# A change to a kernel

A Trainium2 kernel in raw Bass. Each change is traced through the code before it is run; then its result is given, and at the end why.

## The inputs

The reference program's inputs, by name, type and shape:

~~~text
x: float32 [12500, 64]
src: int32 [212500]
dst: int32 [212500]
edge_type_4: int32 [212500]
edge_weight: float32 [212500]
L0_gnn_W: float32 [4, 64, 64]
L0_gnn_b: float32 [4, 64]
L0_gnn_w_ih: float32 [192, 64]
L0_gnn_w_hh: float32 [192, 64]
L0_gnn_b_ih: float32 [192]
L0_gnn_b_hh: float32 [192]
L1_gnn_W1a: float32 [64, 128]
L1_gnn_b1a: float32 [128]
L1_gnn_W1b: float32 [128, 128]
L1_gnn_b1b: float32 [128]
L1_gnn_W2a: float32 [128, 128]
L1_gnn_b2a: float32 [128]
L1_gnn_W2b: float32 [128, 64]
L1_gnn_b2b: float32 [64]
L2_gnn_W: float32 [64, 64]
L2_gnn_b: float32 [64]
L2_gnn_gamma: float32 [64]
L2_gnn_beta: float32 [64]
L3_gnn_W_self: float32 [64, 64]
L3_gnn_b_self: float32 [64]
L3_gnn_W_neigh: float32 [64, 64]
L3_gnn_b_neigh: float32 [64]
~~~

## The kernel

This version passes the check below. Parts that the changes do not touch are left out, as marked.

~~~python
import concourse.bass as bass
from concourse import mybir
from contextlib import ExitStack
N = 12500
H = 64
E = 212500
K = 4
HID = 128
P = 128
NT = -(-N // P)
NP = NT * P
LAST = N - (NT - 1) * P
# ... lines 13 to 36 left out
G_TILES = 6
GROUPS = -(-NT // G_TILES)
SLOTS = 5
NS = 96
SB, NI = 4, 24
# ... lines 42 to 49 stand in the diff
IDX, DL, DK, LO, W0, W1, W2, PEN, CLS, DT = range(REC)
STILE, TYPE = IDX, DK
# ... lines 52 to 57 stand in the diff
CHUNK = NS // G_TILES
PAIRS = CHUNK // 2
EIGHT = 8
OCTS = CHUNK // EIGHT
AHEAD_G = 8
GSTEPS = GROUPS * G_TILES
ECOLS = 1664
EPAD = P * ECOLS
NCLS = K * NS
WPAIRS = NT // 2
FOLD = 24
P_GIN1, P_GIN2A, P_GIN2B, P_GCN, P_SAGE = 4, 5, 6, 7, 8
# ... lines 70 to 76 left out
def build(nc, x, src, dst, edge_type, edge_weight, g_W, g_b, g_w_ih, g_w_hh, g_b_ih, g_b_hh,
          W1a, b1a, W1b, b1b, W2a, b2a, W2b, b2b, gcn_W, gcn_b, gamma, beta,
          W_self, b_self, W_neigh, b_neigh, out):
    fp32, bf16, i32, i16 = mybir.dt.float32, mybir.dt.bfloat16, mybir.dt.int32, mybir.dt.int16
    fp8 = mybir.dt.float8e4
    ALU, ACT, AX = mybir.AluOpType, mybir.ActivationFunctionType, mybir.AxisListType
    ds = bass.ds
    table = [nc.dram_tensor(f"node_rows{p}", [NP, 3 * H], bf16) for p in range(NPASS)]
# ... lines 85 to 91 stand in the diff
    top = ExitStack()
    def sb(name, shape, dt):
        return top.enter_context(nc.sbuf_tensor(name, shape, dt))
    def sem(name):
        return top.enter_context(nc.semaphore(name))
    xs = sb("xs", [P, NT, H], fp32)
    hs = sb("hs", [P, NT, H], fp32)
    rows_now = sb("rows_now", [P, NT, 3 * H], bf16)
# ... lines 100 to 106 left out
        def take(self, n, dt):
            size = {bf16: 2, i16: 2, fp8: 1}.get(dt, 4)
            self.at = -(-self.at // 32) * 32
            a = self.at // size
            self.at += n * size
            assert self.at <= self.size, (self.at, self.size)
            return self.views[dt][:, a:a + n]
# ... lines 114 to 118 left out
        c.at = 2 * SB * RUN * n
# ... lines 120 to 131 left out
    c.at = max(c.at, joined_end)
# ... lines 133 to 135 left out
    loh_at = [c.take(LB * K * P, bf16) for _ in range(2)]
    ring = c.take(3 * LB * CW, bf16).rearrange("p (s f) -> p s f", f=CW)
# ... lines 138 to 144 stand in the diff
    c = Carver(hs_flat, 4 * NT * H)
    src_l, dst_l, type_l = [c.take(ECOLS, i32) for _ in range(3)]
# ... lines 147 to 156 left out
    QC = ECOLS // 4
    rec_stage = [c.take(QC * REC, fp32).rearrange("p (n f) -> p n f", f=REC) for _ in range(2)]
# ... lines 159 to 186 stand in the diff
    left_base = c.take(2, fp32)
    XC = 14
# ... lines 189 to 191 left out
    lane_hot = [prod[:, a * WC * P:(a + 1) * WC * P].rearrange("p (n c) -> p n c", c=P) for a in range(2)]
    prods = prod.rearrange("p (n c) -> p n c", c=NCLS)
    counts = sb("counts", [P, NT, K + 1], fp32)
# ... lines 195 to 197 left out
    tile_col = sb("tile_col", [P, 2], fp32)
# ... lines 199 to 207 left out
    eye_bf = sb("eye_bf", [P, P], bf16)
# ... lines 209 to 259 left out
    agg_sb = sb("agg_sb", [P, K * H], fp32)
    state = [sb(f"state{i}", [P, P], fp32) for i in range(2)]
    turned = sb("turned", [P, 3 * P], fp32)
    gate = sb("gate", [P, 2 * H], fp32)
    cand = sb("cand", [P, H], fp32)
    cand_t = sb("cand_t", [P, H], fp32)
    delta = sb("delta", [P, H], fp32)
# ... lines 267 to 272 stand in the diff
    stage = sb("stage", [P, 3, 2, 3 * H], bf16)
    out_rows = stage[:, :, 0, 0:2 * H].bitcast(fp32)
# ... lines 275 to 282 left out
    ps_agg = [top.enter_context(nc.psum_tensor(f"ps_agg{i}", [P, 1024], fp32)) for i in range(2)]
    ps_pair = [top.enter_context(nc.psum_tensor(f"ps_pair{i}", [P, 512], fp32)) for i in range(2)]
# ... lines 285 to 317 left out
    sums_picked = [sem(f"sums_picked{i}") for i in range(2)]
# ... lines 319 to 324 stand in the diff
    left_copied = sem("left_copied")
    recs_mended = sem("recs_mended")
# ... lines 327 to 344 left out
    pool_ran = sem("pool_ran")
    sp_ran = sem("sp_ran")
# ... lines 347 to 365 left out
    sum_taken = sem("sum_taken")
# ... lines 367 to 427 left out
    QTR = [slice(a * QC, (a + 1) * QC) for a in range(4)]
# ... lines 429 to 437 left out
    class At:
# ... lines 439 to 442 left out
        def d(self, more=0):
            return self.i * 6 + (self.jj + more)
        def tiles(self, more=0):
            return self.i * 6 + (self.base + more)
        def slot3(self, more=0):
            return (self.base + more) % 3
        def uses3(self, more=0):
            return self.i * 2 + (self.base + more) // 3
        def slot6(self, more=0):
            return (self.base + more) % 6
        def uses6(self, more=0):
            return self.i + (self.base + more) // 6
        def half(self, more=0):
            return (self.base + more) % 2
# ... lines 457 to 464 left out
        def three(self, more=0):
            return (self.base + more) % 3
        def backs(self, more=0):
            return self.i * 2 + (self.base + more) // 3 + 1
        def two(self, more=0):
# ... lines 470 to 475 left out
        def steps(self, more=0):
            return self.i * 6 + (self.n + more)
        def pairs(self, more=0):
# ... lines 479 to 483 left out
        def buf(self, more=0):
            return (self.n + more) % 3
        def uses(self, more=0):
# ... lines 487 to 491 left out
        def chunk(self, more=0):
            return (self.n + more) % G_TILES
        def group(self, more=0):
# ... lines 495 to 507 left out
    def next_chunk(at):
        ahead = at.jj + AHEAD_G - GSTEPS
# ... lines 510 to 542 left out
    def _(sp):
        def load_x():
            sp.dma_start(xs[:, 0:NT - 1, :], x[0:(NT - 1) * P, :].rearrange("(d p) f -> p d f", p=P)
                         ).then_inc(x_loaded, 16)
            sp.dma_start(xs[0:LAST, NT - 1, :], x[(NT - 1) * P:N, :]).then_inc(x_loaded, 16)
        sp.wait_ge(pads_set, 1)
        for t, to in ((dst, dst_l), (src, src_l), (edge_type, type_l), (edge_weight, w_l)):
# ... lines 550 to 566 left out
        sp.wait_ge(pads_stored, 16)
        sp.wait_ge(start_ready, 1)
# ... lines 569 to 575 stand in the diff
        def store_grid(q):
            sp.wait_ge(grid_copied, q * 2 + 2)
            sp.sem_inc(sp_ran, 1)
# ... lines 579 to 584 stand in the diff
        def load_back(q):
            sp.wait_ge(grid_stored, q * 16 + 16)
            sp.sem_inc(sp_ran, 1)
# ... lines 588 to 594 left out
        def store_hot(g):
            sp.wait_ge(src_hot_made, g + 1)
            sp.sem_inc(sp_ran, 1)
            sp.dma_start(src_onehots.ap()[ds(g * P, P), :], oh_all_words
                         ).then_inc(src_hot_stored, 16)
# ... lines 600 to 605 stand in the diff
            store_grid(q)
            if not (known and q == 0):
# ... lines 608 to 621 left out
        sp.wait_ge(lo_used, WPAIRS - 1)
# ... lines 623 to 626 left out
        sp.wait_ge(left_stored, 16 * WPAIRS)
# ... lines 628 to 630 left out
        sp.sem_inc(setup_done, 1)
# ... lines 632 to 635 left out
        def load_weights(at, more):
            n = (at.jj + more) % 3
            v = W0 - DL
            sp.dma_start(grec[n][0:ROWS], grid_vals.ap()[ds(at.d(more) * GM, GM), :]
# ... lines 640 to 645 stand in the diff
            j, g = (at.jj + more) % G_TILES, at.i + (at.jj + more) // G_TILES
            if j == 0:
                for b in range(2):
                    sp.wait_ge(raw_written[b], at.i * 48 + (51 * at.p + 3 * ((at.jj + more) // G_TILES) + 3) * 16)
                    sp.sem_inc(sp_ran, 1)
            if at.joined():
                if not (isinstance(at.i, int) and at.base + more < 3):
                    sp.wait_ge(rows_used, at.tiles(more - 2))
                    sp.sem_inc(sp_ran, 1)
# ... lines 655 to 662 left out
        def store_rows(at):
# ... lines 664 to 667 left out
            sp.sem_inc(sp_ran, 1)
# ... lines 669 to 704 left out
        def one_pass(p):
            sp.wait_ge(tile_summed, NT * p + CREDIT_T)
            if p == P_SAGE:
                sp.wait_ge(ch_lo, NCH)
                sp.dma_start(rows_of(p), rows_now[:, :, :]).then_inc(sage_written, 16)
# ... lines 710 to 730 left out
            long_loop(sp, p, 3, one_tile)
            store_rows(At(p, NT - 3))
            store_rows(At(p, NT - 2))
            if p < P_GCN:
                sp.wait_ge(tile_summed, NT * p + CREDIT_T + 6 * CHUNK)
                reload(p, 5)
            store_rows(At(p, NT - 1))
            if p < P_GCN:
                sp.wait_ge(tile_summed, NT * (p + 1) + CREDIT_T)
                reload(p, 6)
            for x3 in range(3):
                sp.wait_ge(stored[x3], stored_before(p + 1, x3))
        for x3 in range(3):
            sp.sem_inc(stored[x3], STORE_KEPT)
# ... lines 745 to 750 left out
    def _(pool):
# ... lines 752 to 765 left out
        g.memset(pad_recs[:, :, DT:DT + 1], float(NT + 1)).then_inc(pads_set, 1)
# ... lines 767 to 786 left out
        pool.sem_inc(pool_ran, 1)
        pool.wait_ge(dst_stored, 16)
        pool.sem_inc(pool_ran, 1)
# ... lines 790 to 795 stand in the diff
            pool.sem_inc(pool_ran, 1)
            pool.wait_ge(tile_summed, at.tiles(CREDIT_T - 2))
            pool.sem_inc(pool_ran, 1)
# ... lines 799 to 807 left out
        for p in range(NPASS):
            if p == P_SAGE:
                rest_of = squares.rearrange("p (d f) -> p d f", f=H)
                pool.wait_ge(bn_scale, 1)
                for a in range(NCH):
                    hc = hs[:, a * CH:(a + 1) * CH, :]
                    g.tensor_tensor(hc, hc, bn_gamma[:, :].rearrange("p (o f) -> p o f", o=1)
                                    .to_broadcast([P, CH, H]), ALU.mult).then_inc(ch_scaled, 1)
                for a in range(NCH + 1):
# ... lines 817 to 821 left out
                    if a >= 1:
                        pool.wait_ge(ch_mid, a)
                        at = slice((a - 1) * CH, a * CH)
                        g.tensor_tensor(rows_now[:, at, 2 * H:3 * H], rest_of[:, at, :], rows_now[:, at, H:2 * H],
                                        ALU.subtract).then_inc(ch_lo, 1)
# ... lines 827 to 835 left out
    def _(pe):
        mm, turn = nc.tensor.matmul, nc.tensor.transpose
# ... lines 838 to 865 left out
        mm(ps_pair[0][0:K, 0:3 * H], bias_k[:, :], ihT[:, :], start=True, stop=True).then_inc(products_made, 1)
# ... lines 867 to 869 left out
        def place_pair(q, first):
# ... lines 871 to 884 left out
            mm(ps_pair[0][:, P + 2:P + 6], ones_b[:, :], row_total, start=True, stop=True).then_inc(base_summed, 1)
# ... lines 886 to 888 left out
            for t in range(2):
                for n in range(WC):
                    last = mm(ps_agg[t][0:GM, 512:512 + NCLS], grid_now[:, t, n, :, :].rearrange("p v u -> p (v u)"),
# ... lines 892 to 902 stand in the diff
        with pe.Fori(1, WPAIRS) as q:
# ... lines 904 to 907 left out
        def general_sums(at):
            p, acc = at.p, ps_agg[at.half()]
# ... lines 910 to 918 left out
            with pe.If(0 < full):
                pe.wait_ge(pair_copied, (step_of(at) if has_step(at) else Step(GSTEPS * (p + 1))).pairs())
                pe.sem_inc(pe_ran, 1)
                with pe.Fori(0, tiles_in_group(at)) as j:
                    lo = pe.value_load(full_lo[0:1, ds(g * G_TILES + j, 1)], min_val=0, max_val=EBATCH)
                    hi = pe.value_load(full_hi[0:1, ds(g * G_TILES + j, 1)], min_val=0, max_val=EBATCH)
                    with pe.If(lo < hi):
                        clear(True)
                        with pe.Fori(lo, hi):
                            pe.reg_add(answers, answers, 1)
                            pe.wait_ge(general_dve, answers)
                            mm(ps_pair[1][:, 0:P], spread, eye_bf[:, :], start=True, stop=True).then_inc(general_pe, 1)
# ... lines 931 to 977 left out
        def grid(at, lo, hi):
            p, acc = at.p, ps_agg[at.half()]
            if lo == 0:
                pe.wait_ge(doh_made, at.tiles(1))
                if at.joined():
                    pe.wait_ge(parts_made, at.tiles(1))
# ... lines 984 to 1000 left out
        def left_over_batch(at, b):
            p, u, acc = at.p, at.slot3(), ps_agg[at.half()]
            if b == 0:
                pe.wait_ge(loh_made, at.tiles(1))
                pe.wait_ge(rows_gathered[u], at.uses3(3) * (16 * LB))
            end = b == LB - 1
            ohs = loh_at[at.half()]
            if p < P_SAGE:
                for k in range(K if p < P_GIN1 else 1):
                    hot = ohs[:, (b * K + k) * P:(b * K + k + 1) * P] if p < P_GIN1 else ohs[:, b * P:(b + 1) * P]
                    for x in range(3):
# ... lines 1012 to 1023 stand in the diff
                              ring[:, u * LB + b, 0:3 * H], start=False, stop=end and a == 2)
            if end:
                last.then_inc(tile_summed, 1)
        def turn_sums(at):
            p = at.p
            pe.wait_ge(sum_taken, at.tiles(1))
# ... lines 1030 to 1069 left out
        def second_product(at):
# ... lines 1071 to 1083 left out
            mm(ps_turn[:, 2 * P:2 * P + n], ones_f[0:1, :], bias, start=False, stop=True).then_inc(mlp_summed, 1)
        def one_tile(at):
            first = isinstance(at.i, int) and at.jj == 0
# ... lines 1087 to 1094 left out
            if at.p < P_SAGE:
# ... lines 1096 to 1102 left out
                left_over_batch(at, 0)
                left_over_batch(at, 1)
# ... lines 1105 to 1114 stand in the diff
            grid(at, 4, 8)
            if prev is not None:
# ... lines 1117 to 1126 left out
            left_over_batch(at, 1)
            sum_pair(6)
# ... lines 1129 to 1135 stand in the diff
                cols, part = CH * H, CH * H // 2
                for a in range(NCH):
# ... lines 1138 to 1158 left out
            end = At(p, NT - 1)
# ... lines 1160 to 1169 left out
    def _(act):
        a_ = nc.scalar.activation
        act.wait_ge(pads_set, 2)
        for to, frm in weight_pieces:
# ... lines 1174 to 1180 left out
        for n in range(NT // XC):
            at = slice(n * XC, (n + 1) * XC)
            a_(rows_now[:, at, 0:H], xs[:, at, :], ACT.Copy).then_inc(x_high, 1)
        def x_middle(n):
            at = slice(n * XC, (n + 1) * XC)
            act.wait_ge(x_rest, n + 1)
            a_(rows_now[:, at, H:2 * H], x_left[n % 2], ACT.Copy).then_inc(x_mid, 1)
        def copy_ranks(q):
            for t in range(2):
                act.wait_ge(rank_summed[t], q + 1)
                a_(before[t], ps_agg[t][:, 0:NCLS], ACT.Copy).then_inc(rank_copied[t], 1)
        def copy_slots(q, first):
            if not first:
                act.wait_ge(grid_stored, q * 16)
                act.sem_inc(act_ran, 1)
            for t in range(2):
                act.wait_ge(grid_placed[t], q + 1)
                a_(grid_out[0:GM, t, :], ps_agg[t][0:GM, 512:512 + NCLS], ACT.Copy).then_inc(grid_copied, 1)
            if not first:
                act.wait_ge(left_stored, q * 16)
# ... lines 1201 to 1207 stand in the diff
                x_middle(n)
            copy_ranks(u)
            copy_slots(u, u == 0)
        act.wait_ge(x_low, NT // XC)
        act.dma_start(rows_of(0), rows_now[:, :, :]).then_inc(first_stored, 16)
# ... lines 1213 to 1216 left out
        def copy_pair(s, m):
# ... lines 1218 to 1220 left out
            if s.joined():
                a_(raw_f[s.raw()][0:ROWS, 2 * m:2 * m + 2, :, :],
                   ps_oct[s.bank(m)][0:ROWS, :].rearrange("p (i b f) -> p i b f", i=2, b=SB),
                   ACT.Copy).then_inc(pair_copied, 1)
                return
            a_(raw[s.raw()][0:ROWS, m // 2, 2 * (m % 2):2 * (m % 2) + 2, 0:3 * H],
               ps_pair[m % 2][0:ROWS, 0:6 * H].rearrange("p (b f) -> p b f", b=2), ACT.Copy).then_inc(pair_copied, 1)
        def move_out(s):
            act.wait_ge(pair_copied, s.pairs(OCTS if s.joined() else PAIRS))
            act.sem_inc(act_ran, 1)
# ... lines 1231 to 1281 left out
        def high(at):
# ... lines 1283 to 1285 left out
            to, frm, _ = parts(at)
# ... lines 1287 to 1293 left out
        def middle(at):
# ... lines 1295 to 1297 left out
            to, _, frm = parts(at)
            act.wait_ge(rest_made, at.i * 6 + lo_before(p) + at.jj + 1)
            a_(to[:, :, H:2 * H], frm, ACT.Copy).then_inc(mid_made, 1)
        def one_tile(at):
            first = isinstance(at.i, int) and at.jj == 0
# ... lines 1303 to 1334 left out
        for p in range(NPASS):
# ... lines 1336 to 1369 left out
            end, normed = At(p, NT - 1), p in (3, P_GIN2B, P_SAGE)
# ... lines 1371 to 1387 left out
    def _(dve):
# ... lines 1389 to 1396 left out
        v.tensor_copy(dst_f, dst_l).then_inc(dst_made, 1)
# ... lines 1398 to 1400 left out
        def record_part(n):
            at, rec = QTR[n], rec_stage[n % 2]
            def word(f):
                return rec[:, :, f]
# ... lines 1405 to 1407 left out
            v.tensor_scalar(s_i, src_l[:, at], 7, None, ALU.arith_shift_right)
            v.tensor_scalar(lo_i, src_l[:, at], P - 1, None, ALU.bitwise_and)
# ... lines 1410 to 1415 stand in the diff
            v.tensor_scalar(word(DL), dl_i, 1.0, None, ALU.add)
            v.tensor_scalar(word(LO), lo_i, 1.0, None, ALU.add)
# ... lines 1418 to 1426 stand in the diff
            v.tensor_copy(w_bf[1], w_rest)
            v.tensor_tensor(pos_b, pos_a, type_l[:, at], ALU.add)
            dve.drain()
            v.tensor_copy(word(W1), w_bf[1])
# ... lines 1431 to 1436 stand in the diff
            cols = to[:, :].rearrange("j (p a) -> j a p", a=ECOLS // P)
# ... lines 1438 to 1442 left out
        v.tensor_scalar(key_f, key_f, float(KEY0), None, ALU.subtract).then_inc(key_made, 1)
# ... lines 1444 to 1447 left out
        v.tensor_copy(row_i[0:NT + 1, :], ps_pair[1][0:NT + 1, 0:1]).then_inc(row_index, 1)
# ... lines 1449 to 1457 left out
        v.scalar_tensor_tensor(out=start_f[0:NT + 1, :], in0=row_f[0:NT + 1, :], scalar=float(ECOLS),
                               in1=start_f[0:NT + 1, :], op0=ALU.mult, op1=ALU.add).then_inc(start_made, 1)
        record_part(3)
        dve.wait_ge(start_turned, 1)
        v.tensor_copy(start_i[:, :], ps_pair[1][0:1, P:P + NT + 1]).then_inc(start_ready, 1)
# ... lines 1463 to 1480 left out
        def x_rest_of(n):
# ... lines 1482 to 1484 left out
            v.tensor_tensor(x_left[n % 2], xs[:, at, :], rows_now[:, at, 0:H], ALU.subtract).then_inc(x_rest, 1)
        def x_low_of(n):
            at = slice(n * XC, (n + 1) * XC)
            dve.wait_ge(x_mid, n + 1)
            v.tensor_tensor(rows_now[:, at, 2 * H:3 * H], x_left[n % 2], rows_now[:, at, H:2 * H], ALU.subtract
                            ).then_inc(x_low, 1)
# ... lines 1491 to 1501 stand in the diff
            dve.drain()
# ... lines 1503 to 1508 left out
            def rank_in_lower(t):
                dve.wait_ge(rank_copied[t], q + 1)
                v.tensor_tensor(prods, hot[t], before[t].rearrange("p (o c) -> p o c", o=1)
                                .to_broadcast([P, WC, NCLS]), ALU.mult).then_inc(sums_picked[t], 1)
            for t in range(2):
                if not first:
                    dve.wait_ge(grid_placed[t], q)
                    dve.sem_inc(dve_ran, 1)
                one_hots(hot[t], NCLS, key_i, t).then_inc(hot_made[t], 1)
            if not first:
                mend_left(q - 1)
                for t in range(2):
                    dve.wait_ge(left_placed[t], q)
                dve.sem_inc(dve_ran, 1)
# ... lines 1523 to 1533 left out
            for t in range(2):
                dve.wait_ge(rank_folded[t], q + 1)
                v.tensor_reduce(out=rank[:, t, :], in_=(ps_turn, ps_gate)[t][:, 0:WC * FOLD]
                                .rearrange("p (n c) -> p n c", c=FOLD), axis=AX.X, op=ALU.add)
# ... lines 1538 to 1545 stand in the diff
            for t in range(2):
                v.tensor_tensor_scan(out=left_sum[:, t, :], data0=ones_f[:, 0:WC], data1=left[:, t, :], initial=0.0,
                                     op0=ALU.mult, op1=ALU.add)
            dve.drain()
            v.tensor_copy(row_total[:, 0:2], left_sum[:, :, WC - 1])
# ... lines 1551 to 1568 stand in the diff
            v.tensor_copy(left_base, ps_pair[0][:, P:P + 2])
            v.tensor_scalar(over_col[:, :], ps_pair[0][:, P + 2:P + 4], float(LEFT), None, ALU.is_gt)
            v.tensor_scalar(wide_col[:, :], ps_pair[0][:, P + 4:P + 6], float(WIN), None, ALU.is_ge)
# ... lines 1572 to 1578 stand in the diff
            v.tensor_scalar(batch_i, spare_i, 7, None, ALU.arith_shift_right)
# ... lines 1580 to 1586 stand in the diff
            at_place(batch)
# ... lines 1588 to 1597 stand in the diff
            dve.drain()
        def mend_left(q):
# ... lines 1600 to 1612 stand in the diff
                dve.wait_ge(src_hot_stored, waits)
            dve.sem_inc(dve_ran, 1)
# ... lines 1615 to 1672 left out
        def tile(t, at):
            return t[:, ds(at.d(), 1), :].rearrange("p o f -> p (o f)")
# ... lines 1675 to 1678 left out
        def twice(columns, rows, n):
            return columns.rearrange("p (g o) -> p g o", o=1).to_broadcast([rows, n, 2])
        def halves(hots, n):
            return hots.rearrange("p (g h o) -> p g h o", g=n, o=2)
        def make_grid(at, more):
# ... lines 1684 to 1687 left out
            if at.p == P_SAGE:
                n, ws = (at.jj + more) % 3, edge_ws[at.half(more)][0:ROWS]
# ... lines 1690 to 1697 left out
        def make_left(at, more):
            rec, ws, hots = lrec[at.slot6(more)], left_ws[at.half(more)], loh_at[at.half(more)]
            dve.wait_ge(lrec_landed[at.slot6(more)], at.uses6(more + 6) * 16)
            if at.p < P_GIN1:
                for b in range(LB):
                    last = v.tensor_scalar(hots[:, b * K * P:(b + 1) * K * P], iota512[:, :],
                                           rec[:, b, 2:3], None, ALU.is_equal)
                last.then_inc(loh_made, 1)
# ... lines 1706 to 1712 stand in the diff
            last = v.tensor_tensor(to[plain], numbers(P, LB), spread(ws[:, 3, :], P, LB), ALU.is_equal)
# ... lines 1714 to 1726 left out
                            ).then_inc(parts_made, 1)
        def take_state(at):
# ... lines 1729 to 1745 stand in the diff
                    v.tensor_tensor(agg_sb[:, :], agg_sb[:, :], more[:, 0:K * H], ALU.add)
                    if p == 0:
                        n = tile(counts, at)[:, 1:K + 1]
                        v.tensor_tensor(n, n, more[:, K * H:EXTRA], ALU.add)
                    dve.drain()
                last = v.tensor_copy(state[at.half()][:, H:H + K + 1], tile(counts, at))
# ... lines 1752 to 1761 stand in the diff
                if p == P_SAGE:
                    dve.drain()
                    last = v.tensor_scalar(to, to, inv_n[:, ds(at.d(), 1)], None, ALU.mult)
            last.then_inc(sum_taken, 1)
# ... lines 1766 to 1770 left out
        def normalize(at):
# ... lines 1772 to 1786 left out
            if p == P_GIN2B:
                v.tensor_scalar(row[:, 0:H], to, rsqrt_n[:, ds(at.d(), 1)], None, ALU.mult).then_inc(row_made, 1)
# ... lines 1789 to 1846 left out
        def general_sums(at):
            p, acc = at.p, ps_agg[at.half()]
            g = at.i + at.jj // G_TILES
            lo_hot, spread, msg, hots = general_views(at)
            typed = acc[:, :].rearrange("p (k w) -> p k w", k=K)
# ... lines 1852 to 1855 left out
            with dve.Fori(0, tiles_in_group(at)) as j:
# ... lines 1857 to 1859 left out
                with dve.If(lo < hi):
# ... lines 1861 to 1917 left out
                    if p < P_GIN1:
                        last = v.tensor_reduce(out=extra[:, ds(j, 1), 0:K * H].rearrange("p o (k f) -> p (o k) f", k=K),
                                               in_=typed[:, :, 0:3 * H].rearrange("p k (a f) -> p k f a", a=3),
                                               axis=AX.X, op=ALU.add)
# ... lines 1922 to 1924 left out
                    else:
                        last = v.tensor_reduce(out=extra[:, ds(j, 1), 0:H].rearrange("p o f -> p (o f)"),
                                               in_=acc[:, 0:3 * H].rearrange("p (a f) -> p f a", a=3),
                                               axis=AX.X, op=ALU.add)
# ... lines 1929 to 1931 left out
        def one_tile(at, careful=False):
# ... lines 1933 to 1964 left out
        def bn_and_norm():
# ... lines 1966 to 1981 left out
            v.tensor_reduce(out=var_all[:, :], in_=ps_gate[:, 0:CH * H // 2].rearrange("p (n f) -> p f n", f=H),
                            axis=AX.X, op=ALU.add).then_inc(bn_var_copied, 1)
# ... lines 1984 to 2014 left out
        for p in range(NPASS):
# ... lines 2016 to 2044 left out
            older, end = At(p, NT - 2), At(p, NT - 1)
# ... lines 2046 to 2072 left out
~~~

## The check

Each version is built for the chip and then run in the instruction-level simulator with its race detector on. The run must end, and the outputs must be finite and agree with the reference within bounds. A version can fail by a data race, a semaphore race, a deadlock, NaN or inf, wrong values, a read of memory that it has not written, or a refusal by the build. The simulator fills memory that was never written with NaN and refuses most reads of bytes that still belong to an earlier tile.

## Change 1, to the kernel above

~~~diff
--- before.py
+++ after.py
@@ -42,8 +42,9 @@
 ROWS = SLOTS * NI
 GB = K * SB
 TILE_SLOTS = ROWS * GB
-LB = 5
+LB = 4
 LEFT = LB * P
+RECS = LB + 1
 WC = 18
 WIN = WC * P
 REC = 10
@@ -52,6 +53,7 @@
 GV = W2 - DL + 1
 GM = GV * SLOTS
 LV = W2 + 1
+OWN_W, OWN_N = K, LV
 CW = 3 * H + 2
 RUN = SB * CW
 RUN_F = SB * H
@@ -85,7 +87,7 @@
     edge_recs = nc.dram_tensor("edge_recs", [EPAD + WIN, REC], fp32)
     dst_rows = nc.dram_tensor("dst_rows", [P, ECOLS], fp32)
     grid_vals = nc.dram_tensor("grid_vals", [NT * GM, NCLS], bf16)
-    left_recs = nc.dram_tensor("left_recs", [NT * P, LB * 8], fp32)
+    left_recs = nc.dram_tensor("left_recs", [NT * P, RECS * 8], fp32)
     src_onehots = nc.dram_tensor("src_onehots", [GROUPS * P, NS * P // 2], bf16)
     bounce = nc.dram_tensor("bounce", [GROUPS * ROWS, NI * RUN], bf16)
     bounce_f = nc.dram_tensor("bounce_f", [GROUPS * ROWS, NI * RUN_F], fp32)
@@ -138,7 +140,7 @@
     grec = [c.take(3 * GB, bf16).rearrange("p (a g) -> p a g", a=3) for _ in range(3)]
     edge_ws = [c.take(6 * GB, bf16).rearrange("p (a g) -> p a g", a=3) for _ in range(2)]
     left_ws = [c.take(8 * LB, bf16).rearrange("p (a g) -> p a g", a=4) for _ in range(2)]
-    lrec = [c.take(LB * 8, fp32).rearrange("p (g f) -> p g f", f=8) for _ in range(6)]
+    lrec = [c.take(RECS * 8, fp32).rearrange("p (g f) -> p g f", f=8) for _ in range(6)]
     squares = work[:, 0:NT * H]
     c = Carver(hs_flat, 4 * NT * H)
     doh_three = [c.take(3 * GB * P, bf16) for _ in range(2)]
@@ -159,28 +161,31 @@
     c = Carver(rows_flat.bitcast(fp32), 6 * NT * H)
     pad_recs = c.take(WC * REC, fp32).rearrange("p (n f) -> p n f", f=REC)
     s_i, lo_i, dt_i, dl_i, sb_i = [c.take(QC, i32) for _ in range(5)]
-    below96, cls_f, pos_a, pos_b, w_rest = [c.take(QC, fp32) for _ in range(5)]
+    below96, cls_f, pos_a, pos_b, w_rest, own_f, own_at, other = [c.take(QC, fp32) for _ in range(8)]
     w_bf = [c.take(QC, bf16) for _ in range(2)]
     c = Carver(work[:, :], WORK)
     lo_two = c.take(2 * TILE_SLOTS, bf16)
     oh_all = c.take(NS * P, fp8).rearrange("p (s q) -> p s q", q=P)
     oh_all_words = oh_all.rearrange("p s q -> p (s q)").bitcast(bf16)
     dst_two = c.take(2 * GB, bf16).rearrange("p (t n) -> p t n", t=2)
-    win = [[c.take(WC * REC, fp32).rearrange("p (n f) -> p n f", f=REC) for _ in range(2)] for _ in range(2)]
+    win = [c.take(2 * WC * REC, fp32).rearrange("p (t n f) -> p t n f", t=2, f=REC) for _ in range(2)]
     hot_b = c.take(WC * NCLS, bf16)
     before = c.take(NCLS, bf16), c.take(NCLS, bf16)
     prod = c.take(WC * NCLS, bf16)
     key_i, lane_i = [c.take(4 * WC, i16).rearrange("p (t n o) -> p t n o", t=2, o=2) for _ in range(2)]
     same = c.take(2 * WC * WC, bf16).rearrange("p (t n m) -> p t n m", t=2, m=WC)
     earlier = c.take(WC * WC, bf16).rearrange("p (o n m) -> p o n m", o=1, m=WC)
-    here, key, rank, ahead, left, left_sum, spare_pos, batch = [
-        c.take(2 * WC, fp32).rearrange("p (t n) -> p t n", t=2) for _ in range(8)]
+    here, key, rank, ahead, left, left_sum, spare_pos, batch, own, placed, own_here = [
+        c.take(2 * WC, fp32).rearrange("p (t n) -> p t n", t=2) for _ in range(11)]
+    own_type = c.take(2 * WC * K, fp32).rearrange("p (t n k) -> p t n k", t=2, k=K)
+    own_two = c.take(4, fp32).rearrange("p (t k) -> p t k", t=2)
+    own_one = [c.take(2, fp32) for _ in range(2)]
     spare_i, batch_i = [c.take(2 * WC, i32).rearrange("p (t n) -> p t n", t=2) for _ in range(2)]
     places = c.take(2 * WC * SLOTS, fp32).rearrange("p (t n u) -> p t n u", t=2, u=SLOTS)
     grid_now = c.take(2 * WC * GM, bf16).rearrange("p (t n v u) -> p t n v u", t=2, n=WC, u=SLOTS)
-    left_now = c.take(2 * WC * LB * LV, bf16).rearrange("p (t n b v) -> p t n b v", t=2, n=WC, b=LB)
+    left_now = c.take(2 * WC * RECS * LV, bf16).rearrange("p (t n b v) -> p t n b v", t=2, n=WC, b=RECS)
     grid_out = c.take(2 * NCLS, bf16).rearrange("p (t c) -> p t c", t=2)
-    left_out = c.take(2 * LB * 8, fp32).rearrange("p (t b f) -> p t b f", t=2, b=LB)
+    left_out = c.take(2 * RECS * 8, fp32).rearrange("p (t b f) -> p t b f", t=2, b=RECS)
     room_all = c.take(NT, fp32)
     row_total = c.take(4, bf16)
     span_f = c.take(NT, fp32)[0:1, :]
@@ -267,6 +272,7 @@
     hidT = sb("hidT", [P, P], fp32)
     row = sb("row", [P, HID], fp32)
     y = sb("y", [P, H], fp32)
+    own_x = [delta, cand]
     o = sb("o", [P, H], fp32)
     mlp = sb("mlp", [P, H], fp32)
     left_over = sb("left_over", [P, HID], fp32)
@@ -319,6 +325,9 @@
     rank_folded = [sem(f"rank_folded{i}") for i in range(2)]
     grid_made = sem("grid_made")
     left_made = sem("left_made")
+    own_known = sem("own_known")
+    own_made = sem("own_made")
+    own_mended = sem("own_mended")
     grid_placed = [sem(f"grid_placed{i}") for i in range(2)]
     left_placed = [sem(f"left_placed{i}") for i in range(2)]
     grid_copied = sem("grid_copied")
@@ -569,7 +578,7 @@
         def load_windows(q, par):
             for t in range(2):
                 at = sp.value_load(start_i[0:1, ds(q * 2 + t, 1)], min_val=0, max_val=E)
-                sp.dma_start(win[par][t], edge_recs.ap()[ds(at, WIN), :].rearrange("(p n) f -> p n f", n=WC)
+                sp.dma_start(win[par][:, t, :, :], edge_recs.ap()[ds(at, WIN), :].rearrange("(p n) f -> p n f", n=WC)
                              ).then_inc(win_loaded[par], 16)
         def two_tiles(q):
             return grid_vals.ap()[ds(q * (2 * GM), 2 * GM), :]
@@ -579,6 +588,8 @@
             sp.dma_start(two_tiles(q).rearrange("(t r) c -> r t c", t=2), grid_out[0:GM]).then_inc(grid_stored, 16)
         def store_left(q):
             sp.wait_ge(recs_mended, q + 1)
+            sp.sem_inc(sp_ran, 1)
+            sp.wait_ge(own_mended, q + 1)
             sp.sem_inc(sp_ran, 1)
             sp.dma_start(left_recs.ap()[ds(q * (2 * P), 2 * P), :].rearrange("(t p) n -> p t n", t=2),
                          left_out.rearrange("p t b f -> p t (b f)")).then_inc(left_stored, 16)
@@ -600,6 +611,8 @@
         def windows(i, u, known):
             q = i * 6 + u
             sp.wait_ge(left_made, q + 1)
+            sp.sem_inc(sp_ran, 1)
+            sp.wait_ge(own_made, q + 1)
             sp.sem_inc(sp_ran, 1)
             if not (known and q + 2 >= WPAIRS):
                 load_windows(q + 2, u % 2)
@@ -640,6 +653,9 @@
                          .rearrange("(v u) c -> v (u c)", u=SLOTS)[v:v + 3, :]
                          .rearrange("v (p n) -> p v n", n=GB)).then_inc(grec_landed[n], 16)
         def load_recs(at, more):
+            if not (isinstance(at.i, int) and at.base + more < 6):
+                sp.wait_ge(sum_taken, at.tiles(more - 5))
+                sp.sem_inc(sp_ran, 1)
             sp.dma_start(lrec[at.slot6(more)].rearrange("p n f -> p (n f)"), left_recs.ap()[ds(at.d(more) * P, P), :]
                          ).then_inc(lrec_landed[at.slot6(more)], 16)
         def load_msgs(at, more):
@@ -790,6 +806,43 @@
         pool.indirect_dma_start(out=open_rows[0:NT + 1, :], out_offset=None, in_=dst_rows.ap(),
                                 in_offset=bass.IndirectOffsetOnAxis(ap=row_i[0:NT + 1, 0:1], axis=0)
                                 ).then_inc(open_row_in, 16)
+        def own_fields(q, par):
+            two, to = win[par], left_now[:, :, :, LB, :]
+            pool.wait_ge(own_known, q + 1)
+            pool.sem_inc(pool_ran, 1)
+            g.tensor_scalar(own_here, own, 0.0, None, ALU.is_lt)
+            for k in range(K):
+                g.tensor_scalar(own_type[:, :, :, k], two[:, :, :, TYPE], float(k), None, ALU.is_equal)
+            pool.drain()
+            flags = own_here.rearrange("p t (n o) -> p t n o", o=1)
+            g.tensor_tensor(to[:, :, :, 0:K], own_type, flags.to_broadcast([P, 2, WC, K]), ALU.mult)
+            g.tensor_tensor(to[:, :, :, K:LV], two[:, :, :, W0:W2 + 1], flags.to_broadcast([P, 2, WC, LV - K]), ALU.mult
+                            ).then_inc(own_made, 1)
+        def own_sums(q):
+            to = left_out[:, :, LB, :]
+            pool.wait_ge(left_copied, q * 2 + 2)
+            pool.sem_inc(pool_ran, 1)
+            g.tensor_tensor(to[:, :, 0:LV], to[:, :, 0:LV],
+                            room_all[:, ds(q * 2, 2)].rearrange("p (t o) -> p t o", o=1).to_broadcast([P, 2, LV]), ALU.mult)
+            pool.drain()
+            g.tensor_tensor(own_two, to[:, :, 0:2], to[:, :, 2:4], ALU.add)
+            g.tensor_tensor(own_one[0], to[:, :, K], to[:, :, K + 1], ALU.add)
+            pool.drain()
+            g.tensor_tensor(own_one[1], own_two[:, :, 0], own_two[:, :, 1], ALU.add)
+            g.tensor_tensor(to[:, :, OWN_W], own_one[0], to[:, :, K + 2], ALU.add)
+            pool.drain()
+            g.tensor_scalar(to[:, :, OWN_N], own_one[1], 1.0, None, ALU.add).then_inc(own_mended, 1)
+        def own_pair(q, par):
+            for t in range(2):
+                pool.wait_ge(left_placed[t], q)
+            pool.sem_inc(pool_ran, 1)
+            own_fields(q, par)
+            own_sums(q - 1)
+        own_fields(0, 0)
+        with pool.Fori(0, (WPAIRS - 1) // 2) as h:
+            for par in range(2):
+                own_pair(h * 2 + (par + 1), (par + 1) % 2)
+        own_sums(WPAIRS - 1)
         pool.wait_ge(setup_done, 1)
         def one_tile(at):
             pool.wait_ge(lrec_landed[at.slot6()], at.uses6(6) * 16)
@@ -892,11 +945,12 @@
                               hot[t][:, n, :], start=n == 0, stop=n == WC - 1)
                 last.then_inc(grid_placed[t], 1)
             pe.wait_ge(left_made, q + 1)
+            pe.wait_ge(own_made, q + 1)
             if not first:
                 pe.wait_ge(left_copied, q * 2)
             for t in range(2):
                 for n in range(WC):
-                    last = mm(ps_pair[t][:, 0:LB * LV], lane_hot[t][:, n, :],
+                    last = mm(ps_pair[t][:, 0:RECS * LV], lane_hot[t][:, n, :],
                               left_now[:, t, n, :, :].rearrange("p b v -> p (b v)"), start=n == 0, stop=n == WC - 1)
                 last.then_inc(left_placed[t], 1)
         place_pair(0, True)
@@ -1012,12 +1066,7 @@
                         n = H + (1 if p == 0 and x == 2 else 0)
                         last = mm(acc[:, k * TYPE_W:k * TYPE_W + n], hot,
                                   ring[:, u * LB + b, x * H:x * H + n], start=False,
-                                  stop=end and p < P_GIN1 and k == K - 1 and x == 2)
-                if end and p >= P_GIN1:
-                    for x in range(3):
-                        last = mm(acc[:, 0:H], eye_bf[:, :],
-                                  rows_now[:, ds(at.d(), 1), x * H:(x + 1) * H].rearrange("p o f -> p (o f)"),
-                                  start=False, stop=x == 2)
+                                  stop=end and k == (K if p < P_GIN1 else 1) - 1 and x == 2)
             else:
                 for a in range(3):
                     last = mm(acc[:, 0:3 * H], ohs[:, (a * LB + b) * P:(a * LB + b + 1) * P],
@@ -1105,10 +1154,9 @@
                 if prev is not None and at.p != P_GCN:
                     second_product(prev)
                 left_over_batch(at, 2)
-                left_over_batch(at, 3)
                 if prev is not None and at.p == P_GCN:
                     second_product(prev)
-                left_over_batch(at, 4)
+                left_over_batch(at, 3)
                 return
             grid(at, 0, 4)
             sum_pair(1)
@@ -1129,7 +1177,6 @@
             left_over_batch(at, 2)
             sum_pair(7)
             left_over_batch(at, 3)
-            left_over_batch(at, 4)
         pe.sem_inc(tile_summed, CREDIT_T)
         for p in range(NPASS):
             if p == P_SAGE:
@@ -1201,7 +1248,7 @@
                 act.sem_inc(act_ran, 1)
             for t in range(2):
                 act.wait_ge(left_placed[t], q + 1)
-                a_(left_out[:, t, :, 0:LV], ps_pair[t][:, 0:LB * LV].rearrange("p (b v) -> p b v", b=LB), ACT.Copy
+                a_(left_out[:, t, :, 0:LV], ps_pair[t][:, 0:RECS * LV].rearrange("p (b v) -> p b v", b=RECS), ACT.Copy
                    ).then_inc(left_copied, 1)
         for u in range(6):
             for n in range(2 * u, min(2 * u + 2, NT // XC)):
@@ -1410,6 +1457,7 @@
             v.tensor_scalar(dt_i, dst_l[:, at], 7, None, ALU.arith_shift_right)
             v.tensor_scalar(dl_i, dst_l[:, at], P - 1, None, ALU.bitwise_and)
             v.tensor_copy(w_bf[0], w_l[:, at])
+            v.tensor_tensor(own_f, src_l[:, at], dst_l[:, at], ALU.is_equal)
             dve.drain()
             v.tensor_scalar(word(STILE), s_i, float(NT), None, ALU.subtract)
             v.tensor_copy(word(TYPE), type_l[:, at])
@@ -1418,9 +1466,12 @@
             v.tensor_copy(word(W0), w_bf[0])
             v.tensor_scalar(sb_i, s_i, SB - 1, None, ALU.bitwise_and)
             v.tensor_scalar(below96, s_i, float(NS), None, ALU.is_lt)
-            v.tensor_scalar(word(PEN), s_i, float(NS), 1000.0, ALU.is_ge, ALU.mult)
+            v.scalar_tensor_tensor(out=own_at, in0=dl_i, scalar=float(LEFT), in1=own_f, op0=ALU.add, op1=ALU.mult)
+            v.tensor_scalar(other, own_f, -1000.0, 1000.0, ALU.mult, ALU.add)
             v.tensor_copy(word(DT), dt_i)
             dve.drain()
+            v.scalar_tensor_tensor(out=other, in0=s_i, scalar=float(NS), in1=other, op0=ALU.is_ge, op1=ALU.mult)
+            v.scalar_tensor_tensor(out=below96, in0=own_f, scalar=0.0, in1=below96, op0=ALU.is_equal, op1=ALU.mult)
             v.tensor_tensor(w_rest, w_l[:, at], word(W0), ALU.subtract)
             v.scalar_tensor_tensor(out=pos_a, in0=sb_i, scalar=-0.75, in1=s_i, op0=ALU.mult, op1=ALU.add)
             dve.drain()
@@ -1431,6 +1482,7 @@
             v.tensor_scalar(cls_f, pos_b, float(SB), 1.0, ALU.mult, ALU.add)
             dve.drain()
             v.tensor_tensor(word(CLS), cls_f, below96, ALU.mult)
+            v.tensor_tensor(word(PEN), other, own_at, ALU.subtract)
             v.tensor_tensor(word(W2), w_rest, word(W1), ALU.subtract).then_inc(recs_made, 1)
         def keep_edges(n, to):
             dve.wait_ge(edges_turned, n + 1)
@@ -1491,11 +1543,14 @@
         def rank_pair(q, uses, par, first, spare_work):
             two = win[par]
             dve.wait_ge(win_loaded[par], uses * 32)
-            for t in range(2):
-                v.tensor_scalar(here[:, t, :], two[t][:, :, DT], tile_col[:, t:t + 1], None, ALU.is_equal)
-            dve.drain()
-            for t in range(2):
-                v.tensor_tensor(key[:, t, :], two[t][:, :, CLS], here[:, t, :], ALU.mult)
+            v.tensor_tensor(here, two[:, :, :, DT],
+                            tile_col[:, :].rearrange("p (t o) -> p t o", o=1).to_broadcast([P, 2, WC]), ALU.is_equal)
+            dve.drain()
+            v.tensor_tensor(key, two[:, :, :, CLS], here, ALU.mult)
+            if not first:
+                dve.wait_ge(own_made, q)
+            v.scalar_tensor_tensor(out=own, in0=two[:, :, :, PEN], scalar=0.0, in1=here, op0=ALU.min, op1=ALU.mult
+                                   ).then_inc(own_known, 1)
             dve.drain()
             v.tensor_copy(key_i.rearrange("p t n o -> p (t n) o"),
                           key.rearrange("p t (n o) -> p (t n) o", o=1).to_broadcast([P, 2 * WC, 2]))
@@ -1538,8 +1593,7 @@
             dve.drain()
             v.tensor_tensor(rank, rank, ahead, ALU.add)
             dve.drain()
-            for t in range(2):
-                v.tensor_tensor(key[:, t, :], rank[:, t, :], two[t][:, :, PEN], ALU.add)
+            v.tensor_tensor(key, rank, two[:, :, :, PEN], ALU.add)
             dve.drain()
             v.scalar_tensor_tensor(out=left, in0=key, scalar=float(SLOTS), in1=here, op0=ALU.is_ge, op1=ALU.mult)
             dve.drain()
@@ -1551,18 +1605,20 @@
             v.tensor_reduce(out=wide_col[:, :], in_=here, axis=AX.X, op=ALU.add)
             dve.drain()
             v.tensor_copy(row_total[:, 2:4], wide_col[:, :]).then_inc(totals_made, 1)
-            v.tensor_tensor(spare_pos, left_sum, left, ALU.subtract)
+            v.scalar_tensor_tensor(out=spare_pos, in0=left_sum, scalar=-1.0, in1=left, op0=ALU.add, op1=ALU.mult)
+            v.scalar_tensor_tensor(out=placed, in0=own, scalar=0.0, in1=left, op0=ALU.is_lt, op1=ALU.add)
             def at_place(numbers):
                 v.tensor_tensor(places, numbers.rearrange("p t (n o) -> p t n o", o=1).to_broadcast([P, 2, WC, SLOTS]),
                                 place_row[:, :].rearrange("p (a b u) -> p a b u", a=1, b=1)
                                 .to_broadcast([P, 2, WC, SLOTS]), ALU.is_equal)
             at_place(rank)
             dve.drain()
+            v.tensor_tensor(spare_pos, spare_pos, own, ALU.subtract)
             for t in range(2):
                 last = v.tensor_tensor(grid_now[:, t, :, :, :],
                                        places[:, t, :, :].rearrange("p n (o u) -> p n o u", o=1)
                                        .to_broadcast([P, WC, GV, SLOTS]),
-                                       two[t][:, :, DL:W2 + 1].rearrange("p n (v o) -> p n v o", o=1)
+                                       two[:, t, :, DL:W2 + 1].rearrange("p n (v o) -> p n v o", o=1)
                                        .to_broadcast([P, WC, GV, SLOTS]), ALU.mult)
             last.then_inc(grid_made, 1)
             dve.wait_ge(base_summed, q + 1)
@@ -1572,7 +1628,8 @@
             dve.drain()
             v.tensor_tensor(over_col[:, :], over_col[:, :], wide_col[:, :], ALU.max)
             for t in range(2):
-                v.tensor_scalar(spare_i[:, t, :], spare_pos[:, t, :], left_base[:, t:t + 1], None, ALU.add)
+                v.scalar_tensor_tensor(out=spare_i[:, t, :], in0=left[:, t, :], scalar=left_base[:, t:t + 1],
+                                       in1=spare_pos[:, t, :], op0=ALU.mult, op1=ALU.add)
             dve.drain()
             v.tensor_copy(full_row[:, ds(q * 2, 2)], over_col[0:1, :])
             v.tensor_scalar(room_all[:, ds(q * 2, 2)], over_col[:, :], -1.0, 1.0, ALU.mult, ALU.add)
@@ -1580,7 +1637,7 @@
             v.tensor_scalar(spare_i, spare_i, P - 1, None, ALU.bitwise_and)
             dve.drain()
             v.tensor_copy(batch, batch_i)
-            v.scalar_tensor_tensor(out=spare_pos, in0=spare_i, scalar=1.0, in1=left, op0=ALU.add, op1=ALU.mult)
+            v.scalar_tensor_tensor(out=spare_pos, in0=spare_i, scalar=1.0, in1=placed, op0=ALU.add, op1=ALU.mult)
             dve.drain()
             v.tensor_copy(lane_i.rearrange("p t n o -> p (t n) o"),
                           spare_pos.rearrange("p t (n o) -> p (t n) o", o=1).to_broadcast([P, 2 * WC, 2]))
@@ -1588,10 +1645,10 @@
             dve.drain()
             for t in range(2):
                 one_hots(lane_hot[t], P, lane_i, t)
-                last = v.tensor_tensor(left_now[:, t, :, :, :],
-                                       places[:, t, :, :].rearrange("p n (b o) -> p n b o", o=1)
+                last = v.tensor_tensor(left_now[:, t, :, 0:LB, :],
+                                       places[:, t, :, 0:LB].rearrange("p n (b o) -> p n b o", o=1)
                                        .to_broadcast([P, WC, LB, LV]),
-                                       two[t][:, :, 0:LV].rearrange("p n (o v) -> p n o v", o=1)
+                                       two[:, t, :, 0:LV].rearrange("p n (o v) -> p n o v", o=1)
                                        .to_broadcast([P, WC, LB, LV]), ALU.mult)
             last.then_inc(left_made, 1)
             v.tensor_scalar(tile_col[:, :], tile_col[:, :], 2.0, None, ALU.add)
@@ -1600,13 +1657,14 @@
             dve.wait_ge(left_copied, q * 2 + 2)
             dve.sem_inc(dve_ran, 1)
             for t in range(2):
-                v.tensor_scalar(left_out[:, t, :, DL:TYPE + 1], left_out[:, t, :, DL:TYPE + 1],
+                v.tensor_scalar(left_out[:, t, 0:LB, DL:TYPE + 1], left_out[:, t, 0:LB, DL:TYPE + 1],
                                 room_all[:, ds(q * 2 + t, 1)], None, ALU.mult)
-            v.scalar_tensor_tensor(out=left_out[:, :, :, IDX].bitcast(i32), in0=left_out[:, :, :, LO], scalar=float(NT),
-                                   in1=left_out[:, :, :, STILE], op0=ALU.mult, op1=ALU.add)
-            dve.drain()
-            v.scalar_tensor_tensor(out=left_out[:, :, :, DK], in0=left_out[:, :, :, TYPE], scalar=float(P),
-                                   in1=left_out[:, :, :, DL], op0=ALU.mult, op1=ALU.add).then_inc(recs_mended, 1)
+            out = left_out[:, :, 0:LB, :]
+            v.scalar_tensor_tensor(out=out[:, :, :, IDX].bitcast(i32), in0=out[:, :, :, LO], scalar=float(NT),
+                                   in1=out[:, :, :, STILE], op0=ALU.mult, op1=ALU.add)
+            dve.drain()
+            v.scalar_tensor_tensor(out=out[:, :, :, DK], in0=out[:, :, :, TYPE], scalar=float(P),
+                                   in1=out[:, :, :, DL], op0=ALU.mult, op1=ALU.add).then_inc(recs_mended, 1)
         def src_hot(q, j, waits):
             dve.wait_ge(lo_back, q * 32 + 32)
             if waits is not None:
@@ -1706,7 +1764,7 @@
                 return
             weights = range(3) if at.p == P_SAGE else ()
             for a, f in [(3, DL)] + [(a, W0 + a) for a in weights]:
-                v.tensor_copy(ws[:, a, :].rearrange("p (g o) -> p g o", o=2), twice(rec[:, :, f], P, LB))
+                v.tensor_copy(ws[:, a, :].rearrange("p (g o) -> p g o", o=2), twice(rec[:, 0:LB, f], P, LB))
             dve.drain()
             plain = 3 if at.p == P_SAGE else 0
             to = [halves(hots[:, a * LB * P:(a + 1) * LB * P], LB) for a in range(4)]
@@ -1729,17 +1787,29 @@
             if at.p < P_GIN1:
                 v.tensor_reduce(out=state[at.half()][:, 0:H],
                                 in_=tile(rows_now, at).rearrange("p (a f) -> p f a", a=3), axis=AX.X, op=ALU.add)
-            elif at.p in (P_GIN2B, P_SAGE):
+            elif at.p < P_SAGE:
+                v.tensor_reduce(out=own_x[at.half()][:, :],
+                                in_=tile(rows_now, at).rearrange("p (a f) -> p f a", a=3), axis=AX.X, op=ALU.add)
+            if at.p in (P_GIN2B, P_SAGE):
                 v.tensor_copy(state[at.half()][:, 0:H], tile(hs if at.p == P_GIN2B else xs, at))
         def take_sums(at, careful=False):
             p, acc = at.p, ps_agg[at.half()]
             more = extra[:, at.place(), :]
+            own_rec = lrec[at.slot6()][:, LB, :]
+            if P_GIN1 <= p < P_SAGE:
+                dve.drain()
             dve.wait_ge(tile_summed, at.tiles(CREDIT_T + 1))
             if p < P_GIN1:
                 typed = acc[:, 0:K * TYPE_W].rearrange("p (k w) -> p k w", k=K)
+                to = agg_sb[:, :].rearrange("p (k f) -> p k f", k=K)
                 if p == 0:
-                    v.tensor_copy(counts[:, ds(at.d(), 1), 1:K + 1].rearrange("p o k -> p (o k)"), typed[:, :, H])
-                v.tensor_copy(agg_sb[:, :].rearrange("p (k f) -> p k f", k=K), typed[:, :, 0:H])
+                    v.tensor_tensor(counts[:, ds(at.d(), 1), 1:K + 1].rearrange("p o k -> p (o k)"), typed[:, :, H],
+                                    own_rec[:, 0:K], ALU.add)
+                v.tensor_tensor(to, own_rec[:, 0:K].rearrange("p (k o) -> p k o", o=1).to_broadcast([P, K, H]),
+                                state[at.half()][:, 0:H].rearrange("p (o f) -> p o f", o=1).to_broadcast([P, K, H]),
+                                ALU.mult)
+                dve.drain()
+                v.tensor_tensor(to, to, typed[:, :, 0:H], ALU.add)
                 if p == 0 or careful:
                     dve.drain()
                 if careful:
@@ -1752,10 +1822,14 @@
             else:
                 to = tile(hs, at) if p == P_GIN2A else agg_sb[:, 0:H]
                 if p == P_SAGE:
-                    last = v.tensor_reduce(out=to, in_=acc[:, 0:3 * H].rearrange("p (a f) -> p f a", a=3), axis=AX.X,
-                                           op=ALU.add)
+                    v.tensor_reduce(out=to, in_=acc[:, 0:3 * H].rearrange("p (a f) -> p f a", a=3), axis=AX.X,
+                                    op=ALU.add)
+                    dve.drain()
+                    v.scalar_tensor_tensor(out=to, in0=tile(xs, at), scalar=own_rec[:, OWN_W:OWN_W + 1], in1=to,
+                                           op0=ALU.mult, op1=ALU.add)
                 else:
-                    last = v.tensor_copy(to, acc[:, 0:H])
+                    last = v.scalar_tensor_tensor(out=to, in0=own_x[at.half()][:, :], scalar=own_rec[:, OWN_N:OWN_N + 1],
+                                                  in1=acc[:, 0:H], op0=ALU.mult, op1=ALU.add)
                 if careful:
                     dve.drain()
                     last = v.tensor_tensor(to, to, more[:, 0:H], ALU.add)
~~~

### Trace

1. The diff in order.
   - Constants: `LB` 5 to 4, `RECS` 5, `OWN_W, OWN_N` = 4, 7.
   - `left_recs`, `lrec`, `left_now` and `left_out` sized by `RECS`; `own_f`, `own_at`, `other` in the rows carver; `win` joined into one tile per parity; `own`, `placed`, `own_here`, `own_type`, `own_two`, `own_one` in `work`.
   - `own_x = [delta, cand]`; semaphores `own_known`, `own_made`, `own_mended`.
   - SP: waits on `own_mended`, `own_made`, and `sum_taken` in `load_recs`.
   - Pool: `own_fields`, `own_sums`, a loop.
   - PE: wait on `own_made`, `RECS * LV` columns, identity products and batch 4 removed.
   - ACT: copy of `RECS` batches.
   - DVE: PEN and CLS recoded, `rank_pair`, `mend_left`, `make_left`, `take_state`, `take_sums`.

2. Space. Rows carver: 720 + 5*1664 + 8*1664 + 2*832 = 24,016 bytes against 6*98*64 = 37,632. The `work` carver grows by 3*144 + 576 + 16 + 16 = 1,040 bytes plus rounding. `WORK` is set in a left-out line, so no total can be checked against it. `RECS` equals the old `LB`, so `left_now`, `left_out` and `lrec` keep their sizes, and 35 PSUM columns stay clear of column 128 in `ps_pair[0]`.

3. Record coding. For a self edge with dl = 10, `own_at` = 10 + 512 = 522, `other` = 0, PEN = -522, and `below96` becomes 0 so CLS = 0. `key = rank + PEN` is negative, so `left` = 0. For another edge with tile >= 96, `other` = 1000 as before. Each dependent pair in `record_part` has a drain between. The values are right.

4. Lane coding. `own` = -522 where `here` is 1. `spare_pos` is (left_sum - 1)*left, then minus `own`: 522. `spare_i` = 0*base + 522, batch 522 >> 7 = 4, lane 522 & 127 = 10, plus 1 times `placed` = 11. Batch 4 is excluded by `places[..., 0:LB]`, and Pool writes batch slot `LB`. A left edge at position 5 with base 3 gives 8, as before. A left edge beyond 511 has zero own flags, and `over_col` compares against `LEFT` = 512, so `room_all` clears the tile and the general path takes over. Closed.

5. Own fields. Columns 0:4 hold type flags, 4:7 the three weight parts. `own_sums` multiplies by room, adds pairs, writes column 4 as the weight sum after a drain, and column 7 as count + 1. For a full tile the count is 0 and column 7 is 1, which keeps the node's own row that the removed `eye_bf` product supplied. Self-loop duplicates add in one lane through the one-hot product. Closed.

6. Can Pool and DVE collide on `own`? DVE waits `own_made >= q` before writing pair q, and Pool waits `own_known >= q + 1` before reading. For q = 0, own_known = 1; for q = 1, DVE needs own_made = 1; last q = 48 needs 48. Pool runs q = 2h + par + 1 for h in 0..23: 1 to 48, with window parity q % 2. SP reloads a window only after `own_made >= q + 1`. Closed.

7. Can Pool overwrite `left_now` batch 4 early? It waits `left_placed[t] >= q` for both t. PE waits `own_made >= q + 1` before the product. `room_all` is written before DVE's `left_made`, then PE, then ACT's `left_copied`, which Pool awaits: ordered. DVE mends batches 0..3 and Pool batch 4, so bytes are disjoint. SP waits both mending semaphores, and ACT waits `left_stored` before the next copy. No cycle: pair q needs only pair q-1's copies. Pool operands are all SBUF, and every op stays inside a core's own partitions; `pool.drain()` stands between dependent ones.

8. `lrec` lives longer. Tile T uses slot T % 6, and its predecessor T-6 is finished when `sum_taken >= T-5`, exactly `at.tiles(more - 5)`. First loads T < 6 skip it. The lead `more` is in left-out lines; up to 5 the wait is satisfied by tiles before the current one. DVE waited for the landing in `make_left` of the same tile. Closed as far as printed.

9. PE's `stop` at k = 3 for typed passes and k = 0 otherwise, x = 2, on the last batch b = 3; both call orders end in batch 3 and raise `tile_summed` once. Each new DVE op reads at most one PSUM operand. `last` is set in SAGE by the later `inv_n` product. `own_x` is used only in passes 4 to 7; its other users `delta` and `cand` belong by name to the gated passes.

10. `take_state` for p < `P_GIN1`: `v.tensor_reduce(out=state[at.half()][:, 0:H], ...)` writes 64 columns. `take_sums` newly reads them on the same engine: `v.tensor_tensor(to, own_rec[:, 0:K]..., state[at.half()][:, 0:H]..., ALU.mult)`. Earlier PE read that block, behind `sum_taken`. Does anything complete the write before this read? The added drain reads `if P_GIN1 <= p < P_SAGE: dve.drain()`, true for p = 4..7 and false for p = 0..3. The next line waits on `tile_summed`, raised by PE's last left-over product, which does not depend on `state`. For p = 0 one op on `counts` intervenes, itself without a drain; for p = 1..3 nothing does. The drain after the product comes too late.

11. Does queue order help? The Trainium skill's VectorE page says the pipeline flush does not make a same-engine read after write safe; a semaphore or an intervening op is what removed the stale read there. Tile 0, p = 1: reduce to `state[0]`, then product from `state[0]`, with no semaphore or drain in these bodies. For the twin case `own_x` the new code puts a drain at the head of `take_sums`, so the two functions are treated as adjacent. The body of DVE `one_tile` is left out and could hold a drain between them; the typed branch of `make_left`, a candidate to stand there, shows none.

12. Weighing. Values, handshakes and slot lifetimes hold. The unordered same-engine read of `state` in the four typed passes is the one printed fault, and the detector would meet it at the first typed tile. It rests partly on the unprinted calling order, so a pass remains possible. The forecast is a data race on `state`.

Verdict before the run: it fails with a data race (chance of passing: 40 in 100).

### Result

The version failed with a data race.

~~~text
RaceCondition: Single-core race (core 0)
WRITE(rows_now) without proper synchronization with prior op READ(rows_now) which is DVE instruction #12418, but this WRITE is only synchronized with DVE instructions through #12417. The current op is SDMA packets on HWDGE queue of SP (qSPDynamicHW) engines 0,1,2,3,4,5,6,7,8,9,10,11,12,13,14,15 (#2758 on engine 0).
Prior Instruction I-220599 : DVE TensorReduce out=[dt.float32@cand_set:[[64, 128], [1, 64]]] in=[dt.bfloat16@rows_now_set+18624:[[18816, 128], [1, 64], [64, 3]]] op=AluOpType.add axis=AxisListType.X 
Current Instruction I-9903 :  SP DMACopy wait:S[stored2]>=3088 out=[dt.bfloat16@rows_now_set+18432:[[18816, 128], [1, 384]]] in=[dt.bfloat16@node_rows6_set+18432:[[18816, 128], [1, 384]]] queue=qSPDynamicHW mode=Copy oob_is_err=True cce_op=AluOpType.bypass single_packet=False ant_dge_precooked=True  update:S[rows_loaded6]+=16
~~~

## Trying a fix

The prior `TensorReduce` into `cand` reads `rows_now` at 18624 = 97 * 192, tile 97. The SP DMA, updating `rows_loaded6`, writes from 18432 = 96 * 192 over 384 columns, tiles 96 and 97, out of `node_rows6`: likely `reload(5, 6)`. SP is ordered through DVE #12417; the reduce is #12418. That reload waits for `tile_summed`, PE's count. It sufficed while the removed `eye_bf` product read the node's own rows; the new reduce in `take_state` needs no PE result and leaves that count silent about it. Pass 5 likely stores no rows, which elsewhere would order SP after DVE. The repair must count DVE: `sum_taken`, raised after the drained reduce and the `tile_summed` wait, covers both readers. The printed wait before `reload(p, 5)` counts PE too.

~~~diff
--- before.py
+++ after.py
@@ -749,9 +749,9 @@
             store_rows(At(p, NT - 2))
             if p < P_GCN:
-                sp.wait_ge(tile_summed, NT * p + CREDIT_T + 6 * CHUNK)
+                sp.wait_ge(sum_taken, NT * p + 6 * CHUNK)
                 reload(p, 5)
             store_rows(At(p, NT - 1))
             if p < P_GCN:
-                sp.wait_ge(tile_summed, NT * (p + 1) + CREDIT_T)
+                sp.wait_ge(sum_taken, NT * (p + 1))
                 reload(p, 6)
             for x3 in range(3):
~~~

`sum_taken` carries no credit: its count after tile 95 is NT * p + 96, after tile 97 NT * (p + 1). DVE raises it behind its own reduce and PE's sums, so both reads are ordered before the reload. DVE needs neither reload to finish those tiles, so a deadlock is unlikely. Reloads inside the loop are left out; none was reported before this one. A later fault in passes 6 to 8 remains the main risk. Chance of passing: 70 in 100.

The patched version passed the check.

The pass confirms that ordering the reloads behind DVE's sums removes the reported race. The patch cures it. Each wait now holds SP until DVE has taken the sums up to the last tile counted, which comes after the reduce that has to be covered; in the passes that store rows, the stores have likely ordered SP after those sums already. The change to the wait before `reload(p, 5)` was not tested alone. Pass 5's missing stores and the deadlock argument rest on left-out lines; the patched version was not run on a chip.

## Why change 1 failed

The rule is that an overwrite has to be ordered after every earlier read of its bytes, whichever engine reads, by the wait just before it or by other ordering. It comes from the message itself. Before the change, the reader of a node's own rows in passes 4 to 7 was a PE product ahead of the `tile_summed` increment, so the wait on PE's count protected the reload. The Trainium skill's architecture page calls unsynchronised concurrent access a real hazard, so a chip could sum new rows.

The trace in hindsight. The verdict, a data race, was right; the cause was wrong: the trace blamed `state`, the message names `rows_now`.

Step 12, "Values, handshakes and slot lifetimes hold", is false: the reload's wait did not cover DVE's read. So is its "the one printed fault". Its "the detector would meet it at the first typed tile" is also false: the report is about a reduce that only passes 4 to 7 make, after the typed passes. Step 5 noted the removed `eye_bf` product but did not follow its read of `rows_now`.

Step 2's 24,016 omits the 32-byte rounding of 720 to 736; `take` gives 24,032.

The patched version keeps step 10's `state` sequence unchanged and passes, so the detector did not object there; the chip stays unsettled. Steps 8, 9 and 10 leaned on left-out lines: the load lead, other users of `delta` and `cand`, and the calling order.

To carry over. When a read moves from one engine to another, list every later overwrite of that buffer and check that something orders it after the new reader's completion; a count that only the old reader raises no longer shows that by itself.
